# A change to a kernel

A Trainium2 kernel in raw Bass. Each change is traced through the code before it is run; then its result is given, and at the end why.

## The inputs

From the reference program:

~~~python
kernel_name = 'mk_prb_d1_jaxref_r8_17feb4'
~~~

The reference program's inputs, by name, type and shape:

~~~text
L0_attn_x: float32 [4, 512, 256]
L0_attn_W_q: float32 [256, 256]
L0_attn_W_kv: float32 [256, 256]
L0_attn_W_o: float32 [256, 256]
L0_ffn_sw1: float32 [2, 256, 176]
L0_ffn_sb1: float32 [2, 176]
L0_ffn_sw2: float32 [2, 176, 256]
L0_ffn_sb2: float32 [2, 256]
L0_ffn_rw1: float32 [32, 256, 176]
L0_ffn_rb1: float32 [32, 176]
L0_ffn_rw2: float32 [32, 176, 256]
L0_ffn_rb2: float32 [32, 256]
L0_ffn_router_w: float32 [256, 32]
L0_ffn_router_b: float32 [32]
~~~

## The kernel

This version passes the check below. Parts that the changes do not touch are left out, as marked.

~~~python
import numpy as np
from contextlib import ExitStack
import concourse.bass as bass
from concourse import mybir
F32, F16, I32, U16, U8 = mybir.dt.float32, mybir.dt.float16, mybir.dt.int32, mybir.dt.uint16, mybir.dt.uint8
P = 128
B, S, D = 4, 512, 256
TOK = B * S
NT = TOK // P
TB = S // P
KD = D // P
HEADS = 16
HD = D // HEADS
NF = HD // 2
E = 32
NS = 2
EA = E + NS
# ... lines 18 to 22 left out
TABLE = P
NBLK = TABLE - 1
EPS = 1e-5
SC = 16.0
NPROD = 3
GS = 2
NW = EA // GS
assert GS == NS and E % GS == 0
# ... lines 31 to 35 left out
FAR = float(3 << 22)
NONE = -3.0e38
assert (TOK * TOPK + E * (P - 1) + E - TOPK) // P <= NBLK and TABLE % LOAD == 0
C_PIDX = 0
C_TOKID = C_PIDX + 1
C_IDENT = C_TOKID + NT
C_HEADSUM = C_IDENT + P
C_ALL = C_HEADSUM + HEADS
# ... lines 44 to 50 left out
def build(nc, a, out):
# ... lines 52 to 55 left out
    with ctx:
        def sb(name, shape, dt):
            return ctx.enter_context(nc.sbuf_tensor(name, shape, dt))
        def sem(name):
            return ctx.enter_context(nc.semaphore(name))
# ... lines 61 to 63 left out
        XR = sb("XR", [P, NT * D], F32)
# ... lines 65 to 72 left out
        SR = sb("SR", [P, NT * D], F32)
# ... lines 74 to 76 left out
        TR = sb("TR", [P, KD * TOK], F32)
# ... lines 78 to 85 left out
        TE = NT * E
        ROW = E + 2
        prb = cut(TR, 0, TE).rearrange("p (t e) -> p t e", t=NT)
# ... lines 89 to 93 left out
        again = cut(TR, at, TE // 2, F16)
# ... lines 95 to 97 left out
        G1, G2 = GS * KD * HID, GS * 2 * D
        W1 = sb("W1", [P, NW * G1], F32)
        W2 = sb("W2", [P, NW * G2], F32)
        GR = sb("GR", [P, 3 * (G1 + G2)], F32)
        GR_WORDS = 3 * (G1 + G2)
        def raw_first(step):
            slot = step + AHEAD_SLOTS
            return cut(W1, slot * G1, G1) if slot < NW else cut(GR, (slot - NW) * (G1 + G2), G1)
        def raw_second(step):
            slot = step + AHEAD_SLOTS
            words, n = (SH * D, P) if step == NW - 1 else (G2, HC)
            return cut(W2, slot * G2, words, rows=n) if slot < NW else cut(GR, (slot - NW) * (G1 + G2) + G1, words, rows=n)
        w1sh, w1sl = (cut(W1, (NW - 1) * G1 + i * G1 // 2, G1 // 2, F16).rearrange("p (k h) -> p k h", k=KD) for i in range(2))
        w2sh, w2sl = (cut(W2, (NW - 1) * G2 + i * SH * D // 2, SH * D // 2, F16) for i in range(2))
# ... lines 112 to 117 left out
        assert LISTS + 2 * TOPK * D + 4 * S <= (NW - 1) * G1
# ... lines 119 to 137 left out
        ones_s = cut(GR, LASTBUF + TOK // 2, S)
        assert LASTBUF + TOK // 2 + S <= GR_WORDS
        places = [(W1, LISTS), (W1, LISTS + TOPK * D), (GR, TOK // 2), (W2, WHOLE)]
        rows = [cut(*places[r], TOPK * D) for r in range(ROWS)]
        sums = [cut(W1, SPARE + i * D, D) for i in range(2)]
        assert TOK // 2 + TOPK * D <= LASTBUF and WHOLE + TOPK * D <= (NW - 1) * G2
        b2p = [sb(f"b2{h}", [E + NS, D], F16) for h in "hl"]
        aw = [[sb(f"aw{n}{h}", [P, KD, D], F16) for h in "hl"] for n in "qk"]
        bw = [sb(f"bw{h}", [P, NPROD, D], F16) for h in "hl"]
        cf = sb("cf", [P, C_ALL], F32)
        ch = sb("ch", [P, H_ALL], F16)
        rw = sb("rw", [P, KD, E], F32)
        rb = sb("rb", [P, E], F32)
        b1, b1s = (sb(n, [HC, E * 2], F32) for n in ("b1", "b1s"))
        b1sh, b1shs = (sb(n, [P, SH], F32) for n in ("b1sh", "b1shs"))
        b2 = sb("b2", [E + NS, D], F32)
        stats = sb("stats", [P, NT, 6], F32)
        mv = sb("mv", [P, NT, 2], F32)
        std, rstd, rstd1, t16a, t16b = (sb(n, [P, NT], F32) for n in ("std", "rstd", "rstd1", "t16a", "t16b"))
        rwc = sb("rwc", [P, KD, E], F32)
# ... lines 158 to 164 stand in the diff
        slot_h, blk_h = (sb(n, [P, NT, TOPK], F16) for n in ("slot_h", "blk_h"))
        row_of = sb("row_of", [P, NT, TOPK], I32)
        token_of = sb("token_of", [P, TABLE], I32)
        unused = cut(XR, 0, TABLE)
        ebc = sb("ebc", [P, 1], F32)
        experts = sb("experts", [1, TABLE], I32)
        NV = 2 * TB * HEADS
        sv, rv, rvi = (sb(n, [P, NV], F32) for n in ("sv", "rv", "rvi"))
        xs_dram = nc.dram_tensor("xs_dram", [TOK, XROW], U16, kind="Internal").ap()
        y_dram = nc.dram_tensor("y_dram", [NBLK * P, D], F32, kind="Internal").ap()
        ps = [ctx.enter_context(nc.psum_tensor(f"ps{i}", [P, 512], F32)) for i in range(8)]
        ps_x = [ps[i][:, 0:D].bitcast(F16) for i in (0, 1)]
        ps_h = [ps[i][0:HC, 0:2 * P] for i in (2, 3, 6)]
        ps_y = [ps[i][:, 0:D] for i in (4, 5, 7)]
        logits, left = ([ps[at + h][:, 0:NT // 2 * ROW].rearrange("p (t e) -> p t e", e=ROW) for h in range(2)] for at in (4, 0))
        ident32, headsum = cf[:, C_IDENT:C_IDENT + P], cf[:, C_HEADSUM:C_ALL]
        tri, ones16, ident16 = (ch[:, i:i + P] for i in (H_TRI, H_ONES, H_IDENT))
        counting = ch[:, H_COUNT:H_SLOT].rearrange("p (s k) -> p s k", k=TOPK)
        slots = ch[:, H_SLOT:H_NEG]
        minus16 = ch[:, H_NEG:H_ALL]
        s_x = [sem(f"s_x{g}") for g in range(B)]
        s_raw, s_const, s_cf, s_rw = sem("s_raw"), sem("s_const"), sem("s_cf"), sem("s_rw")
        s_sent, s_prod, s_rcp = sem("s_sent"), sem("s_prod"), sem("s_rcp")
        s_one, s_csum, s_rwc, s_again = sem("s_one"), sem("s_csum"), sem("s_rwc"), sem("s_again")
        s_w = [sem(f"s_w{step}") for step in range(NW)]
        s_wh, s_wd = sem("s_wh"), sem("s_wd")
        s_up, s_uh, s_ul = sem("s_up"), sem("s_uh"), sem("s_ul")
        s_ab, s_abs, s_abl = sem("s_ab"), sem("s_abs"), sem("s_abl")
        s_lt, s_lte = sem("s_lt"), sem("s_lte")
        s_xn, s_xh, s_xs, s_xsd = sem("s_xn"), sem("s_xh"), sem("s_xs"), sem("s_xsd")
        s_gs, s_gd, s_xT = sem("s_gs"), sem("s_gd"), sem("s_xT")
        s_d = sem("s_d")
        s_var, s_std, s_ln = sem("s_var"), sem("s_std"), sem("s_ln")
        s_tr, s_xt = sem("s_tr"), sem("s_xt")
        s_log, s_dl, s_exp = sem("s_log"), sem("s_dl"), sem("s_exp")
# ... lines 200 to 202 left out
        s_eb, s_ebr = sem("s_eb"), sem("s_ebr")
        s_lists = sem("s_lists")
        s_bias = sem("s_bias")
        s_hold = sem("s_hold")
        s_g = [sem(f"s_g{r}") for r in range(XRING)]
        s_T, s_X, s_H, s_R, s_C, s_S, s_L, s_Y = (sem("s_" + n) for n in "TXHRCSLY")
        s_yd = [sem(f"s_yd{r}") for r in range(RING)]
        s_acc = sem("s_acc")
        s_r = [sem(f"s_r{r}") for r in range(ROWS)]
        s_row = sem("s_row")
        s_sum, s_add, s_rest = sem("s_sum"), sem("s_add"), sem("s_rest")
        s_gt, s_gtc, s_gtl = sem("s_gt"), sem("s_gtc"), sem("s_gtl")
        s_sp, s_spc = sem("s_sp"), sem("s_spc")
        s_sq, s_nm, s_rt = sem("s_sq"), sem("s_nm"), sem("s_rt")
        s_rv, s_rx, s_ex = sem("s_rv"), sem("s_rx"), sem("s_ex")
        s_p32, s_ph, s_pl = sem("s_p32"), sem("s_ph"), sem("s_pl")
        s_sh, s_shr, s_shh, s_shl = sem("s_sh"), sem("s_shr"), sem("s_shh"), sem("s_shl")
        s_v = sem("s_v")
        s_o = sem("s_o")
        s_out = sem("s_out")
# ... lines 223 to 229 stand in the diff
        N_SMALL = 2 * KD + NPROD
# ... lines 231 to 237 stand in the diff
        def low_done(eng, step):
            if step < PE_STEPS:
                eng.wait_ge(s_ul, 2 * GS * (step + 1))
            else:
                eng.wait_ge(s_wd, 2 * (step + 1 - PE_STEPS))
        def high_done(step):
            return 2 * (step + 1 - PE_STEPS)
        def stored(r):
            return 16 * len(range(r, NBLK, RING))
        def hold(eng, s, value):
            eng.wait_ge(s, value)
            eng.sem_inc(s_hold, 1)
        def small(c):
            return (aw[c // KD], c % KD) if c < 2 * KD else (bw, c - 2 * KD)
        def small_bank(c):
            return ps[(6, 2, 3, 4)[c // 2]][:, c % 2 * D:(c % 2 + 1) * D]
        def unit(u):
            step, part = divmod(u, 2 * GS)
            raw, hi, lo = split(step)[part // GS]
            rows, words = (P, KD * HID) if part < GS else (HC, 2 * D)
            return ps[2 + u % 2][0:rows, 0:words], raw[:, part % GS, :], hi[:, part % GS, :], lo[:, part % GS, :]
        def split(step):
            raw = [raw_first(step), raw_second(step)]
            if step == NW - 1:
                return [(raw[0], cut(W1, step * G1, G1 // 2, F16), cut(W1, step * G1 + G1 // 2, G1 // 2, F16)),
                        (raw[1], w2sh, w2sl)]
            both = [cut(W1, step * G1, G1, F16).rearrange("p (e s n) -> p e s n", e=GS, s=2),
                    cut(W2, step * G2, G2, F16, rows=HC).rearrange("p (e s n) -> p e s n", e=GS, s=2)]
            return [(r.rearrange("p (e n) -> p e n", e=GS), w[:, :, 0, :], w[:, :, 1, :]) for r, w in zip(raw, both)]
# ... lines 267 to 271 left out
        def expert_numbers(engine):
            numbers = []
            def of(blk):
                if blk == len(numbers):
                    numbers.extend(nc.values_load_multi_w_load_instructions(
                        experts[0:1, blk:blk + LOAD], engines=[engine], min_val=0, max_val=E - 1,
                        skip_runtime_bounds_check_because="the table holds the least of a count and E - 1")[1])
                return numbers[blk]
            return of
        def at_byte(t, at, words, dt):
            return t.bitcast(U8)[:, bass.ds(at, words * (4 if dt == F32 else 2))].bitcast(dt)
        with nc.Block() as block:
            @block.sync
            def _(eng):
                for g in range(B):
                    eng.dma_start(xn[:, g * TB:(g + 1) * TB, :],
                                  a["x"][g].rearrange("(t p) d -> p t d", p=P)).then_inc(s_x[g], 16)
                def weights(step):
                    eng.dma_start(raw_first(step), a["w1"][:, step * G1:(step + 1) * G1]).then_inc(s_w[step], 16)
                    eng.dma_start(raw_second(step),
                                  a["w2s"] if step == NW - 1 else a["w2"][:, step * G2:(step + 1) * G2]).then_inc(s_w[step], 16)
                for step in range(PE_STEPS):
                    weights(step)
                for dst, name in zip((*w_raw, f_mat, g_mat), ("wq", "wkv", "woT", "f_mat", "g_mat")):
                    eng.dma_start(dst, a[name]).then_inc(s_raw, 16)
# ... lines 297 to 307 stand in the diff
                                            xs_dram[g * S:(g + 1) * S, 0:2 * D]).then_inc(s_xT, 16)
# ... lines 309 to 314 stand in the diff
                eng.dma_start(acc, a["x"].rearrange("b (t p) d -> p (b t) d", p=P)).then_inc(s_acc, 16)
                with eng.Fori(0, B) as b:
                    for tt in range(TB):
                        t = TB * b + tt
                        hold(eng, s_rest, STORED + TB * b + tt + 1)
                        hold(eng, s_add, TB * b + tt + 1)
                        eng.dma_start(out.rearrange("b s d -> (b s) d")[bass.ds(t * P, P), :],
                                      acc[:, bass.ds(t, 1), :].rearrange("p a d -> p (a d)")).then_inc(s_out, 16)
# ... lines 323 to 340 stand in the diff
                eng.wait_ge(s_lists, 2)
                eng.wait_ge(s_xsd, 16)
                eng.wait_ge(s_gd, 16)
                for blk in range(NBLK):
                    if blk >= XRING:
                        eng.wait_ge(s_Y, blk - XRING + 1)
                    if blk > AHEAD:
                        eng.wait_ge(s_T, blk - AHEAD)
                    eng.indirect_dma_start(
                        out=xg[blk % XRING].bitcast(U16), out_offset=None, in_=xs_dram,
                        in_offset=bass.IndirectOffsetOnAxis(ap=token_of[:, blk:blk + 1], axis=0)).then_inc(s_g[blk % XRING], 16)
                for r in range(RING):
                    eng.wait_ge(s_yd[r], stored(r))
                eng.wait_ge(s_L, NBLK)
                def attention_heard(n):
                    if n == 7:
                        eng.wait_ge(s_nm, 1)
                    elif n == 12:
                        eng.wait_ge(s_ex, 2)
                    elif n == 15:
# ... lines 361 to 404 left out
            def _(eng):
# ... lines 406 to 416 left out
                def unit_high(u):
                    if u % (2 * GS) == 0:
                        eng.wait_ge(s_w[u // (2 * GS)], 32)
                    _, raw, hi, _ = unit(u)
                    eng.activation(hi, raw, ACT.Copy, scale=SC).then_inc(s_uh, 1)
                def unit_low(u):
                    psum, _, _, lo = unit(u)
                    eng.wait_ge(s_up, u + 1)
                    eng.activation(lo, psum, ACT.Copy, scale=SC).then_inc(s_ul, 1)
                def units_split(some):
                    for u in some:
                        unit_high(u)
                        if u >= 1:
                            unit_low(u - 1)
                def small_high(c):
                    w, k = small(c)
                    eng.wait_ge(s_ab, min(c | 1, N_SMALL - 1) + 1)
                    eng.activation(w[0][:, k, :], small_bank(c), ACT.Copy, scale=SC).then_inc(s_abs, 1)
                eng.wait_ge(s_cf, 16)
                eng.activation(warm[:, :], cf[:, C_IDENT:C_IDENT + 1], ACT.Sqrt).then_inc(s_bias, 1)
                def columns_out(c):
                    g, k = c // KD, c % KD
                    eng.wait_ge(s_tr, c + 1)
                    eng.activation(xT32[:, k, g * S:(g + 1) * S], ps[c % 4][:, :], ACT.Copy).then_inc(s_xt, 1)
                def logits_out(g):
                    eng.wait_ge(s_lt, g + 1)
                    eng.activation(log_T[:, g * S:(g + 1) * S], ps[6 + g % 2][0:E, :], ACT.Copy).then_inc(s_lte, 1)
                for g in range(B):
                    for k in range(KD):
                        columns_out(KD * g + k)
                    if 1 <= g < B - 1:
                        logits_out(g - 1)
                eng.wait_ge(s_var, 1)
                eng.activation(std[:, :], t16a[:, :], ACT.Sqrt).then_inc(s_std, 1)
                logits_out(B - 2)
# ... lines 452 to 465 stand in the diff
                def tokens(t):
                    r = t % 3
                    eng.wait_ge(s_oh, 2 * t + 1)
                    if t >= 3:
# ... lines 470 to 486 stand in the diff
                    tokens(t)
                    if t == 2:
                        eng.wait_ge(s_gates, 1)
                        eng.activation(gates_s, gates[:, :, :], ACT.Copy, scale=1.0 / (SC * SC)).then_inc(s_gs, 1)
                        eng.wait_ge(s_gs, 1)
                        eng.dma_start(xs_dram[:, 2 * D:].rearrange("(t p) c -> p t c", p=P),
                                      gates_s.rearrange("p t e -> p (t e)").bitcast(U16).rearrange("p (t e) -> p t e", t=NT)
                                      ).then_inc(s_gd, 16)
                for step in range(PE_STEPS, SOON):
                    high(step)
                def constants_late():
                    low_done(eng, NW - 1)
                    eng.activation(ones_s, ones16[:, 0:1].to_broadcast([P, S]), ACT.Copy).then_inc(s_gtc, 1)
                    eng.activation(gT[0][E:E + NS, :], ones16[E:E + NS, 0:1].to_broadcast([NS, TOK]), ACT.Copy,
                                   scale=SC / NS).then_inc(s_gtc, 1)
                    eng.activation(b2p[0][:, :], b2[:, :], ACT.Copy, scale=SC).then_inc(s_gtc, 1)
                    eng.activation(warm[:, :], cf[:, C_IDENT:C_IDENT + 1], ACT.Sqrt).then_inc(s_bias, 1)
                eng.wait_ge(s_bias, 4)
                eng.wait_ge(s_lists, 2)
                expert = expert_numbers(mybir.EngineType.Activation)
# ... lines 507 to 533 left out
                def spectra_out(b, first=False):
                    if not first:
                        hold(eng, s_v, STEPS * (b - 1) + 5)
                    for c in range(4):
                        dst = (q32, k32)[c // 2][:, c % 2, :]
                        hold(eng, s_sp, 4 * b + c + 1)
                        eng.activation(dst, ps[c][:, :], ACT.Copy, scale=1.0 / (SC * SC)).then_inc(s_spc, 1)
                        hold(eng, s_spc, 4 * b + c + 1)
                        eng.activation(work[c], dst, ACT.Square).then_inc(s_sq, 1)
                def roots(b):
                    hold(eng, s_nm, b + 1)
                    eng.activation(sv[:, :], ps[0][:, 0:NV], ACT.Sqrt).then_inc(s_rt, 1)
                def units(b, chunks):
                    hold(eng, s_shl, SH * b + 1)
                    for c in chunks:
                        n = SHC[c]
                        hold(eng, s_sh, SH * b + c + 1)
                        eng.activation(h32s[0:n, c, :], ps[6 + c % 2][0:n, :], ACT.Relu,
# ... lines 552 to 566 left out
                spectra_out(0, first=True)
# ... lines 568 to 572 left out
                with eng.Fori(0, B - 1) as b:
# ... lines 574 to 580 left out
                products_high(B - 1)
            @block.vector
            def _(eng):
                n_d = [0]
                def own(ins):
                    ins.then_inc(s_d, 1)
                    n_d[0] += 1
                    eng.wait_ge(s_d, n_d[0])
                eng.memset(ones32, 1.0 / D).then_inc(s_one, 1)
                own(eng.memset(ones_e[:, :], 1.0))
                for h in range(2):
                    eng.memset(logits[h][:, :, E:ROW], NONE).then_inc(s_sent, 1)
                for t in range(NT):
                    if t == 2 * TB:
                        eng.wait_ge(s_csum, 1)
                        for k in range(KD):
                            eng.scalar_tensor_tensor(rwc[:, k, :], ps[7][:, 0:E], -1.0, rw[:, k, :],
                                                     ALU.mult, ALU.add).then_inc(s_rwc, 1)
                    eng.wait_ge(s_x[t // TB], 16)
                    eng.bn_stats(stats[:, t, :], xn[:, t, :]).then_inc(s_ln, 1)
                for t in range(NT):
                    eng.wait_ge(s_ln, t + 1)
                    eng.bn_aggr(mv[:, t, :], stats[:, t, :]).then_inc(s_ln, 1)
                eng.wait_ge(s_ln, 2 * NT)
                eng.tensor_scalar(t16a[:, :], mv[:, :, 1], EPS, None, ALU.add).then_inc(s_var, 1)
                eng.wait_ge(s_std, 1)
                own(eng.reciprocal(t16b[:, :], std[:, :]))
                own(eng.tensor_tensor(t16b[:, :], t16b[:, :], t16a[:, :], ALU.mult))
                own(eng.tensor_tensor(t16b[:, :], t16b[:, :], std[:, :], ALU.add))
# ... lines 610 to 620 stand in the diff
                for h in range(2):
                    eng.tensor_tensor(logits[h][:, :, 0:E], logits[h][:, :, 0:E],
                                      rstd1[:, halves[h]].unsqueeze(2).to_broadcast([P, HALF, E]), ALU.mult).then_inc(s_top, 1)
                for h in range(2):
                    eng.wait_ge(s_top, h + 1)
                    eng.tensor_tensor(logits[h][:, :, 0:E], logits[h][:, :, 0:E],
                                      rb[:, :].unsqueeze(1).to_broadcast([P, HALF, E]), ALU.add).then_inc(s_top, 1)
                for t in range(NT):
                    if t % HALF == 0:
                        eng.wait_ge(s_top, 3 + t // HALF)
                    eng.max(m8[:, t, :], logits[t // HALF][:, t % HALF, 0:E]).then_inc(s_top, 1)
                eng.wait_ge(s_top, 4 + NT)
                own(eng.memset(m8[:, :, TOPK:8], NONE))
                for t in range(NT):
                    eng.match_replace(left[t // HALF][:, t % HALF, :], m8[:, t, :], logits[t // HALF][:, t % HALF, :], NONE).then_inc(s_top, 1)
                for h in range(2):
                    eng.wait_ge(s_top, 4 + NT + (h + 1) * HALF)
                    eng.tensor_scalar(mask[:, halves[h], :], left[h][:, :, 0:E], NONE / 2, None, ALU.is_lt).then_inc(s_mask, 1)
                for h in range(2):
                    eng.tensor_tensor(logits[h][:, :, 0:E], logits[h][:, :, 0:E],
                                      m8[:, halves[h], 0:1].to_broadcast([P, HALF, E]), ALU.subtract).then_inc(s_dl, 1)
                def small_low(c):
                    w, k = small(c)
# ... lines 644 to 651 stand in the diff
                below = ps[1][:, :]
# ... lines 653 to 663 stand in the diff
                own(eng.tensor_tensor(below, pos, below, ALU.add))
                own(eng.scalar_tensor_tensor(rank, below.rearrange("p (e t) -> p t e", e=E), 1.0, mask, ALU.add, ALU.mult))
                for t in range(NT):
                    eng.max(posk[:, t, :], rank[:, t, :]).then_inc(s_top, 1)
                eng.wait_ge(s_top, 4 + 3 * NT)
                place = posk[:, :, 0:TOPK]
                blk_f = ps[0][:, 0:NT * TOPK].rearrange("p (t k) -> p t k", t=NT)
                own(eng.tensor_scalar(blk_f, place, -(P / 2 + 0.5), 1.0 / P, ALU.add, ALU.mult))
                own(eng.tensor_scalar(blk_f, blk_f, FAR, FAR, ALU.add, ALU.subtract))
                eng.tensor_scalar(blk_h[:, :, :], blk_f, 1.0, None, ALU.add).then_inc(s_blk, 1)
                eng.scalar_tensor_tensor(slot_h[:, :, :], blk_f, -float(P), place, ALU.mult, ALU.add).then_inc(s_blk, 1)
                for t in range(NT):
                    r = t % 3
                    if t >= 3:
                        eng.wait_ge(s_tab, TOPK * (t - 2))
                    if t == 0:
                        eng.wait_ge(s_xs, NT)
                    eng.wait_ge(s_blk, 1)
                    eng.tensor_tensor(oh_raw[:, r, :, :], counting, blk_h[:, t, :].unsqueeze(1).to_broadcast([P, P, TOPK]),
                                      ALU.is_equal).then_inc(s_oh, 1)
                    eng.wait_ge(s_blk, 2)
                    eng.tensor_tensor(oh_slot[:, r, :, :], counting, slot_h[:, t, :].unsqueeze(1).to_broadcast([P, P, TOPK]),
                                      ALU.is_equal).then_inc(s_oh, 1)
                    if t == 0:
                        eng.wait_ge(s_prod, 1)
                        own(eng.tensor_reduce(t16a[:, :], gates[:, :, :], AX, ALU.add))
                        eng.reciprocal(t16b[:, :], t16a[:, :]).then_inc(s_rcp, 1)
                    elif t == 3:
                        own(eng.tensor_scalar(row_of[:, :, :], place, 1.0, None, ALU.subtract))
                    elif t == 4:
                        own(eng.tensor_scalar(nblk[:, :], cum[:, :], cf[:, C_PIDX:C_PIDX + 1], None, ALU.is_le))
# ... lines 695 to 702 stand in the diff
                eng.scalar_tensor_tensor(token_of[:, :], ps[7][:, 0:TABLE], -1.0, unused, ALU.add, ALU.add).then_inc(s_lists, 1)
                def low(step):
                    eng.wait_ge(s_wh, high_done(step))
                    for raw, w_hi, w_lo in split(step):
                        eng.scalar_tensor_tensor(w_lo, raw, SC, w_hi, ALU.mult, ALU.subtract).then_inc(s_wd, 1)
                def gates_out(n, bank):
                    raw, cols = ps[bank][0:E, D:2 * D], slice(n * 2 * P, (n + 1) * 2 * P)
                    own(eng.tensor_scalar(gT[0][0:E, cols], raw, SC, None, ALU.mult))
                    eng.scalar_tensor_tensor(gT[1][0:E, cols], raw, SC, gT[0][0:E, cols], ALU.mult, ALU.subtract).then_inc(s_gtl, 1)
                def beside(blk):
                    if blk in LOW_AT:
                        low(LOW_AT[blk])
                    if blk == 52:
                        eng.wait_ge(s_gtc, 3)
                        eng.scalar_tensor_tensor(b2p[1][:, :], b2[:, :], SC, b2p[0][:, :], ALU.mult, ALU.subtract).then_inc(s_gtl, 1)
                def tokens_out(blk):
                    eng.wait_ge(s_T, blk + 1)
                    if blk in PIECE_AT:
                        gates_out(PIECE_AT.index(blk), blk % 2)
                    eng.tensor_copy(xgT[:, blk % RING, :, :].rearrange("p c s -> p (c s)"), ps_x[blk % 2]).then_inc(s_X, 1)
# ... lines 723 to 725 left out
                def units_lo(blk):
                    eng.wait_ge(s_C, blk + 1)
                    eng.tensor_tensor(h_lo[:, blk % RING, :, :], h32[:, blk % RING, :, :], h_hi[:, blk % RING, :, :],
                                      ALU.subtract).then_inc(s_S, 1)
# ... lines 730 to 733 left out
                def attention(b):
                    def needs(n):
                        eng.wait_ge(s_v, STEPS * b + n)
                    def inverse_norms(step):
# ... lines 738 to 742 left out
                        if step == 1:
                            eng.tensor_tensor(rv[:, :], rv[:, :], ps[0][:, 0:NV], ALU.mult).then_inc(s_v, 1)
                        elif step == 2:
                            eng.tensor_tensor(rv[:, :], rv[:, :], sv[:, :], ALU.add).then_inc(s_v, 1)
                        else:
                            eng.reciprocal(rvi[:, :], rv[:, :]).then_inc(s_rv, 1)
                    def normalise(step):
                        eng.wait_ge(s_ex, 2 * b + step + 1)
                        if step == 0:
                            ins = eng.tensor_tensor(kn32, k32, ps[1][:, :].unsqueeze(1).to_broadcast([P, 2, S]), ALU.mult)
                        else:
                            ins = eng.scalar_tensor_tensor(qn32, q32, SC, ps[2][:, :].unsqueeze(1).to_broadcast([P, 2, S]),
                                                           ALU.mult, ALU.mult)
                        ins.then_inc(s_v, 1)
                    def sum_over_time(c):
                        needs(4)
                        eng.tensor_tensor_scan(kc32[:, c, :], ones_s, kn32[:, c, :], 0.0, ALU.mult, ALU.add).then_inc(s_v, 1)
                    def products(step):
                        needs(9 if step == 4 else 7)
                        if step < 2:
                            eng.tensor_tensor(work[4 + step], qn32[:, step, :], kc32[:, 1 - step, :], ALU.mult).then_inc(s_v, 1)
                        elif step < 4:
                            c = step - 2
                            eng.tensor_tensor(prod32[:, c, :], qn32[:, c, :], kc32[:, c, :], ALU.mult).then_inc(s_p32, 1)
                        else:
                            eng.tensor_tensor(prod32[:, 2, :], work[4], work[5], ALU.add).then_inc(s_p32, 1)
                    def units_low(c):
                        n = SHC[c]
                        eng.wait_ge(s_shh, SH * b + c + 1)
                        eng.tensor_tensor(hs_lo[0:n, c, bass.ds(b * S, S)], h32s[0:n, c, :], hs_hi[0:n, c, bass.ds(b * S, S)],
                                          ALU.subtract).then_inc(s_shl, 1)
                    def products_low(c):
                        eng.wait_ge(s_ph, NPROD * b + c + 1)
                        eng.tensor_tensor(p_lo[:, c, bass.ds(b * S, S)], prod32[:, c, :], p_hi[:, c, bass.ds(b * S, S)],
                                          ALU.subtract).then_inc(s_pl, 1)
# ... lines 778 to 783 left out
                def rest(t):
# ... lines 785 to 787 left out
                    eng.scalar_tensor_tensor(tile(t), ps[4 + t % 2][:, 0:D], 1.0 / (SC * SC), tile(t),
                                             ALU.mult, ALU.add).then_inc(s_rest, 1)
                def routed(t, count=TOPK):
# ... lines 791 to 793 left out
                    eng.tensor_reduce(sums[t % 2], rows[t % ROWS][:, 0:count * D].rearrange("p (k d) -> p d k", k=count),
                                      AX, ALU.add).then_inc(s_sum, 1)
# ... lines 796 to 798 left out
                    ins = eng.tensor_tensor(tile(t), sums[t % 2], tile(t), ALU.add)
# ... lines 800 to 805 left out
                    eng.tensor_tensor(tile(t), rows[t % ROWS][:, count * D:], tile(t), ALU.add).then_inc(s_add, 1)
# ... lines 807 to 818 left out
                for b in range(B - 1):
# ... lines 820 to 841 left out
            def _(eng):
                eng.sem_inc(s_rest, STORED)
                eng.sem_inc(s_shl, 1)
                def raw_columns(g):
                    eng.wait_ge(s_x[g], 16)
                    for k in range(KD):
# ... lines 848 to 850 left out
                        for tt in range(TB):
                            ins = eng.transpose(ps[c % 4][:, tt * P:(tt + 1) * P], xn[:, g * TB + tt, k * P:(k + 1) * P], ident32)
                        ins.then_inc(s_tr, 1)
                def raw_logits(g):
# ... lines 855 to 857 left out
                    for k in range(KD):
                        ins = eng.matmul(ps[6 + g % 2][0:E, :], rwc[:, k, :], xT32[:, k, g * S:(g + 1) * S],
                                         start=(k == 0), stop=(k == KD - 1))
                    ins.then_inc(s_lt, 1)
                def logits_back(g):
                    eng.wait_ge(s_lte, g + 1)
                    for t in range(g * TB, (g + 1) * TB):
                        ins = eng.transpose(logits[t // (NT // 2)][:, t % (NT // 2), 0:E], log_T[:, t * P:(t + 1) * P], ident32[0:E, 0:E])
                    return ins
                def small_weights(c):
                    if c == N_EARLY:
                        eng.wait_ge(s_ul, UNITS)
                        eng.wait_ge(s_exp, 1)
                    for k in range(KD):
                        if c < 2 * KD:
                            lhs, m, rhs = w_raw[c // KD], c % KD, f_mat
                        else:
                            lhs, m, rhs = g_mat, c - 2 * KD, w_raw[2]
                        ins = eng.matmul(small_bank(c), lhs[:, k, m * P:(m + 1) * P], rhs[:, k, :],
                                         start=(k == 0), stop=(k == KD - 1))
                    ins.then_inc(s_ab, 1)
# ... lines 879 to 882 left out
                for k in range(KD):
                    ins = eng.matmul(ps[7][:, 0:E], ones32, rw[:, k, :], start=(k == 0), stop=(k == KD - 1))
# ... lines 885 to 888 left out
                raw_logits(0)
                raw_columns(2)
                raw_logits(1)
                logits_back(0)
                raw_columns(3)
                raw_logits(2)
                logits_back(1)
                raw_logits(3)
                logits_back(2)
                logits_back(3).then_inc(s_log, 1)
                def unit_product(u):
                    if u >= 2:
                        eng.wait_ge(s_ul, u - 1)
                    if u % (2 * GS) == 0:
                        eng.wait_ge(s_w[u // (2 * GS)], 32)
                    psum, raw, hi, _ = unit(u)
                    n = raw.shape[0]
                    eng.matmul(psum, ident32[0:n, 0:n], raw, start=True, stop=False)
                    eng.wait_ge(s_uh, u + 1)
                    eng.matmul(psum, minus16[0:n, 0:n], hi, start=False, stop=True).then_inc(s_up, 1)
# ... lines 909 to 926 stand in the diff
                    eng.wait_ge(s_tok, t + 1)
                    for k in range(TOPK):
                        eng.matmul(ps[7][:, 0:P], oh_slot[:, r, :, k], oh_blk[:, r, :, k],
# ... lines 930 to 936 stand in the diff
                    if blk >= 2:
                        eng.wait_ge(s_X, blk - 1)
                    for c in range(4):
                        ins = eng.transpose(ps_x[blk % 2][:, c * P:(c + 1) * P], xg[r][:, c * P:(c + 1) * P], ident16)
                    if blk in PIECE_AT:
                        n = PIECE_AT.index(blk)
                        for half in range(2):
                            ins = eng.transpose(ps[blk % 2][0:E, D + half * P:D + (half + 1) * P], gates[:, 2 * n + half, :], ident32)
                    ins.then_inc(s_T, 1)
                expert = expert_numbers(mybir.EngineType.PE)
                def layer1(blk):
                    r = blk % RING
                    at = expert(blk) * (4 * KD * HID)
                    w1 = {(m, k, part): at_byte(W1[:, :], at + 2 * (part * KD * HID + k * HID + m * HC), HC, F16)
                          for m in range(2) for k in range(KD) for part in range(2)}
                    for ap in w1.values():
                        eng.lower_ap(ap, for_matmul_weights=True)
                    eng.wait_ge(s_X, blk + 1)
                    if blk < E and blk % GS == 0:
                        low_done(eng, blk // GS)
# ... lines 957 to 980 left out
                eng.wait_ge(s_lists, 2)
                eng.wait_ge(s_abl, N_SMALL)
                pipeline([(-3, layer2), (0, layer1), (3, transposes)])
                low_done(eng, NW - 1)
                eng.wait_ge(s_gtl, 1 + PIECES)
                eng.wait_ge(s_xT, 16 * B)
                eng.wait_ge(s_R, 2 * NBLK)
                eng.wait_ge(s_Y, NBLK)
                def spectra(b, first=False):
                    if not first:
                        eng.wait_ge(s_rv, b)
                        eng.wait_ge(s_v, STEPS * (b - 1) + 5)
                    for c in range(4):
                        if not first:
# ... lines 995 to 997 left out
                        for k in range(KD):
                            for wp, xp in ((w[0], xT_hi), (w[0], xT_lo), (w[1], xT_hi)):
                                ins = eng.matmul(ps[c][:, :], wp[:, k, m * P:(m + 1) * P], xp[:, k, bass.ds(b * S, S)],
# ... lines 1001 to 1003 left out
                def shared_units(b, chunks, first=False):
                    for c in chunks:
                        if not (first and c < 2):
# ... lines 1007 to 1009 left out
                        for k in range(KD):
                            for wp, xp in ((w1sh, xT_hi), (w1sh, xT_lo), (w1sl, xT_hi)):
                                ins = eng.matmul(ps[6 + c % 2][0:SHC[c], :], wp[:, k, units], xp[:, k, bass.ds(b * S, S)],
# ... lines 1013 to 1015 left out
                def norms(b):
                    eng.wait_ge(s_sq, 4 * b + 4)
                    for n in range(2):
                        for tt in range(TB):
                            at = (n * TB + tt) * HEADS
                            for c in range(2):
                                ins = eng.matmul(ps[0][:, at:at + HEADS], work[2 * n + c][:, tt * P:(tt + 1) * P], headsum,
                                                 start=(c == 0), stop=(c == 1))
                    ins.then_inc(s_nm, 1)
                def spread(b):
                    for j, n in enumerate((1, 0)):
                        eng.wait_ge(s_rx, 2 * b + j + 1)
                        for tt in range(TB):
                            ins = eng.transpose(ps[1 + j][:, tt * P:(tt + 1) * P], rvx[:, n, tt * P:(tt + 1) * P], ident32)
                        ins.then_inc(s_ex, 1)
                def second_layers(b, tiles):
                    eng.wait_ge(s_pl, NPROD * b + NPROD)
                    eng.wait_ge(s_shl, SH * b + SH + 1)
                    for tt in tiles:
# ... lines 1035 to 1042 left out
                        for j, (lhs, rhs) in enumerate(parts):
                            ins = eng.matmul(ps[4 + tt % 2][:, 0:D], lhs, rhs, start=(j == 0), stop=(j == len(parts) - 1))
                        ins.then_inc(s_o, 1)
                for b in range(2):
                    spectra(b, first=b == 0)
                    shared_units(b, (0, 1), first=b == 0)
# ... lines 1049 to 1063 left out
                with eng.Fori(0, B - 2) as b:
                    batch(b)
                batch(B - 2, last=True)
                second_layers(B - 1, range(TB))
# ... lines 1068 to 1100 left out
def kernel(**inputs):
# ... lines 1102 to 1125 left out
    out = nc.dram_tensor("out", (B, S, D), F32, kind="ExternalOutput").ap()
# ... lines 1127 to 1129 left out
~~~

## The check

Each version is built for the chip and then run in the instruction-level simulator with its race detector on. The run must end, and the outputs must be finite and agree with the reference within bounds. A version can fail by a data race, a semaphore race, a deadlock, NaN or inf, wrong values, a read of memory that it has not written, or a refusal by the build. The simulator fills memory that was never written with NaN and refuses most reads of bytes that still belong to an earlier tile.

## Change 1, to the kernel above

~~~diff
--- before.py
+++ after.py
@@ -158,7 +158,7 @@
         warm = sb("warm", [P, 1], F32)
         gates = sb("gates", [P, NT, E], F32)
         m8 = sb("m8", [P, NT, 8], F32)
-        cnt, nblk, cum, first = (sb(n, [P, E], F32) for n in ("cnt", "nblk", "cum", "first"))
+        nblk, cum, first = (sb(n, [P, E], F32) for n in ("nblk", "cum", "first"))
         ones_e = sb("ones_e", [P, E], F32)
         posk = sb("posk", [P, NT, 8], F32)
         blk_f = sb("blk_f", [P, NT, TOPK], F32)
@@ -223,7 +223,7 @@
         AHEAD = 4
         PIECES = NT // 2
         PIECE_AT = [56 + 7 * n for n in range(PIECES)]
-        XT_AT = [6 + 8 * g for g in range(B)]
+        XT_AT = [18 + 7 * g for g in range(B)]
         STEPS = 9
         STORED = 2
         N_RAW, N_CONST = 5, 6
@@ -231,7 +231,8 @@
         PE_STEPS, SOON = 2, 4
         UNITS = 2 * GS * PE_STEPS
         N_EARLY = 2
-        FIRST_LOADS = 9
+        FIRST_LOADS, EARLY_LOADS = 9, 12
+        LOAD_AT = {3 * n: EARLY_LOADS + n for n in range(NW - EARLY_LOADS)}
         LOW_AT = {1 + 23 * n // 10: SOON + n for n in range(NW - SOON)}
         HIGH_AT = {max(0, blk - 2): step for blk, step in LOW_AT.items()}
         assert all(blk < GS * step for blk, step in LOW_AT.items()) and len(HIGH_AT) == NW - SOON
@@ -297,11 +298,10 @@
                 for step in range(PE_STEPS, FIRST_LOADS):
                     weights(step)
                 eng.wait_ge(s_gd, 16)
-                for step in range(FIRST_LOADS, NW - 1):
+                for step in range(FIRST_LOADS, EARLY_LOADS):
                     weights(step)
                 eng.wait_ge(s_csum, 1)
                 eng.wait_ge(s_ab, N_SMALL)
-                weights(NW - 1)
                 eng.wait_ge(s_xsd, 16)
                 def xT_out(g):
                     eng.dma_start_transpose(xT[:, :, g * S:(g + 1) * S].bitcast(U16),
@@ -309,6 +309,8 @@
                 for blk in range(NBLK):
                     if blk in XT_AT:
                         xT_out(XT_AT.index(blk))
+                    if blk in LOAD_AT:
+                        weights(LOAD_AT[blk])
                     eng.wait_ge(s_Y, blk + 1)
                     eng.dma_start(y_dram[blk * P:(blk + 1) * P, :], yb[:, blk % RING, :]).then_inc(s_yd[blk % RING], 16)
                 eng.wait_ge(s_L, NBLK)
@@ -323,18 +325,22 @@
                 eng.wait_ge(s_out, 16 * NT)
             @block.gpsimd
             def _(eng):
-                eng.wait_ge(s_xn, NT)
-                for g in range(B):
+                def rows_low(g):
                     t = slice(g * TB, (g + 1) * TB)
                     eng.wait_ge(s_xh, g + 1)
                     eng.tensor_tensor(xs[:, t, 1, :], xn[:, t, :], xs[:, t, 0, :], ALU.subtract).then_inc(s_xs, TB)
-                    if g == 0:
-                        eng.wait_ge(s_log, 1)
-                        eng.memset(again, 1.0).then_inc(s_again, 1)
-                        eng.wait_ge(s_again, 1)
-                        eng.memset(again.rearrange("p (e t) -> p e t", e=E)[:, :, 0], 0.0).then_inc(s_again, 1)
+                eng.wait_ge(s_xn, NT // 2)
+                eng.wait_ge(s_log, 1)
+                eng.memset(again, 1.0).then_inc(s_again, 1)
+                eng.wait_ge(s_again, 1)
+                eng.memset(again.rearrange("p (e t) -> p e t", e=E)[:, :, 0], 0.0).then_inc(s_again, 1)
+                rows_low(0)
+                rows_low(1)
+                eng.wait_ge(s_xn, NT)
                 eng.wait_ge(s_exp, 2)
                 eng.tensor_tensor(gates[:, :, :], prb[:, :, :], mask, ALU.mult).then_inc(s_prod, 1)
+                rows_low(2)
+                rows_low(3)
                 eng.wait_ge(s_rcp, 1)
                 eng.tensor_tensor(gates[:, :, :], gates[:, :, :], t16b[:, :].unsqueeze(2).to_broadcast([P, NT, E]),
                                   ALU.mult).then_inc(s_gates, 1)
@@ -452,14 +458,22 @@
                 logits_out(B - 1)
                 eng.wait_ge(s_bias, 1)
                 eng.activation(warm[:, :], cf[:, C_IDENT:C_IDENT + 1], ACT.Exp).then_inc(s_bias, 1)
-                for g in range(B):
+                def rows_high(g):
                     t = slice(g * TB, (g + 1) * TB)
                     eng.wait_ge(s_xn, (g + 1) * TB)
                     eng.activation(xs[:, t, 0, :], xn[:, t, :], ACT.Copy).then_inc(s_xh, 1)
-                    if g == 0:
-                        eng.wait_ge(s_log, 1)
-                    if g < GS:
-                        units_split(range(2 * g, 2 * g + 2))
+                HALF = NT // 2
+                rows_high(0)
+                eng.wait_ge(s_log, 1)
+                units_split(range(2))
+                rows_high(1)
+                units_split(range(2, 2 * GS))
+                for h in range(2):
+                    eng.wait_ge(s_dl, h + 1)
+                    eng.activation(prb[:, h * HALF:(h + 1) * HALF, :], logits[h][:, :, 0:E], ACT.Exp).then_inc(s_exp, 1)
+                unit_low(2 * GS - 1)
+                rows_high(2)
+                rows_high(3)
                 eng.wait_ge(s_const, 16 * N_CONST)
                 eng.activation(b1s[:, :], b1[:, :], ACT.Copy, scale=SC).then_inc(s_bias, 1)
                 eng.activation(b1shs[:, :], b1sh[:, :], ACT.Copy, scale=SC / NS).then_inc(s_bias, 1)
@@ -470,17 +484,16 @@
                         eng.wait_ge(s_tab, TOPK * (t - 2))
                     eng.activation(oh_blk[:, r, :, :], oh_raw[:, r, :, :], ACT.Copy,
                                    scale=cf[:, C_TOKID + t:C_TOKID + t + 1]).then_inc(s_tok, 1)
-                HALF = NT // 2
                 for c in range(N_EARLY):
                     small_high(c)
-                for h in range(2):
-                    eng.wait_ge(s_dl, h + 1)
-                    eng.activation(prb[:, h * HALF:(h + 1) * HALF, :], logits[h][:, :, 0:E], ACT.Exp).then_inc(s_exp, 1)
+                for u in range(2 * GS, UNITS):
+                    unit_high(u)
+                    if u > 2 * GS:
+                        unit_low(u - 1)
+                unit_low(UNITS - 1)
                 eng.wait_ge(s_xs, NT)
                 eng.dma_start(xs_dram[:, 0:2 * D].rearrange("(t p) c -> p t c", p=P),
                               xs.rearrange("p t h d -> p t (h d)").bitcast(U16)).then_inc(s_xsd, 16)
-                units_split(range(2 * GS, UNITS))
-                unit_low(UNITS - 1)
                 for c in range(N_EARLY, N_SMALL):
                     small_high(c)
                 for t in range(NT):
@@ -610,11 +623,13 @@
                 own(eng.reciprocal(rstd[:, :], t16b[:, :]))
                 own(eng.tensor_scalar(rstd1[:, :], rstd[:, :], 2.0, None, ALU.mult))
                 own(eng.tensor_scalar(rstd[:, :], rstd[:, :], 2.0 * SC, None, ALU.mult))
-                for t in range(NT):
+                def normalised(t):
                     eng.wait_ge(s_tr, KD * (t // TB + 1))
                     eng.tensor_scalar(xn[:, t, :], xn[:, t, :], mv[:, t, 0:1], rstd[:, t:t + 1],
                                       ALU.subtract, ALU.mult).then_inc(s_xn, 1)
                 HALF = NT // 2
+                for t in range(HALF):
+                    normalised(t)
                 halves = [slice(h * HALF, (h + 1) * HALF) for h in range(2)]
                 eng.wait_ge(s_log, 1)
                 eng.wait_ge(s_const, 16 * N_CONST)
@@ -644,8 +659,8 @@
                     eng.wait_ge(s_abs, min(c | 1, N_SMALL - 1) + 1)
                     eng.scalar_tensor_tensor(w[1][:, k, :], small_bank(c), SC, w[0][:, k, :],
                                              ALU.mult, ALU.subtract).then_inc(s_abl, 1)
-                for c in range(N_EARLY):
-                    small_low(c)
+                for t in range(HALF, NT):
+                    normalised(t)
                 eng.wait_ge(s_cnt, 1)
                 eng.wait_ge(s_again, 2)
                 upto = ps[0][:, :]
@@ -653,11 +668,12 @@
                 upto_et = upto.rearrange("p (e t) -> p e t", e=E)
                 eng.wait_ge(s_mask, 2)
                 own(eng.tensor_tensor_scan(upto, again, upto, 0.0, ALU.mult, ALU.add))
-                own(eng.tensor_scalar(nblk[:, :], upto_et[:, :, NT - 1], P / 2 - 0.5, 1.0 / P, ALU.add, ALU.mult))
-                own(eng.tensor_scalar(nblk[:, :], nblk[:, :], FAR, None, ALU.add))
-                own(eng.tensor_scalar(nblk[:, :], nblk[:, :], FAR, 1.0, ALU.subtract, ALU.max))
-                own(eng.tensor_tensor_scan(cum[:, :], ones_e[:, :], nblk[:, :], 0.0, ALU.mult, ALU.add))
-                own(eng.tensor_tensor(first[:, :], cum[:, :], nblk[:, :], ALU.subtract))
+                nblk_p = ps[5][:, D + E:D + 2 * E]
+                own(eng.tensor_scalar(nblk_p, upto_et[:, :, NT - 1], P / 2 - 0.5, 1.0 / P, ALU.add, ALU.mult))
+                own(eng.tensor_scalar(nblk_p, nblk_p, FAR, None, ALU.add))
+                own(eng.tensor_scalar(nblk_p, nblk_p, FAR, 1.0, ALU.subtract, ALU.max))
+                own(eng.tensor_tensor_scan(cum[:, :], ones_e[:, :], nblk_p, 0.0, ALU.mult, ALU.add))
+                own(eng.tensor_tensor(first[:, :], cum[:, :], nblk_p, ALU.subtract))
                 own(eng.scalar_tensor_tensor(pos.rearrange("p (e t) -> p e t", e=E), first[:, :].unsqueeze(2).to_broadcast([P, E, NT]),
                                              float(P), upto_et, ALU.mult, ALU.add))
                 eng.wait_ge(s_cnt, 2)
@@ -695,8 +711,8 @@
                         own(eng.tensor_reduce(first[:, 0:1], nblk[:, :], AX, ALU.add))
                         eng.tensor_scalar(ebc[:, :], first[:, 0:1], float(E - 1), None, ALU.min).then_inc(s_eb, 1)
                 eng.wait_ge(s_ebr, 1)
-                eng.tensor_copy(experts[:, :], ps[6][0:1, 0:TABLE]).then_inc(s_lists, 1)
-                for c in range(N_EARLY, N_SMALL):
+                eng.tensor_copy(experts[:, :], ps[5][0:1, D + P:D + P + TABLE]).then_inc(s_lists, 1)
+                for c in range(N_SMALL):
                     small_low(c)
                 eng.wait_ge(s_tab, NT * TOPK)
                 own(eng.tensor_scalar(unused, ps[7][:, 0:TABLE], 0.0, cf[:, C_TOKID:C_TOKID + 1], ALU.is_equal, ALU.mult))
@@ -909,18 +925,17 @@
                 eng.wait_ge(s_const, 16 * N_CONST)
                 for u in range(2 * GS):
                     unit_product(u)
-                eng.wait_ge(s_raw, 16 * N_RAW)
-                for c in range(N_EARLY):
-                    small_weights(c)
                 eng.wait_ge(s_mask, 2)
                 mask_et = mask.rearrange("p t e -> p e t")
                 eng.matmul(ps[0][:, :], ones16, mask_et, start=True, stop=True).then_inc(s_cnt, 1)
                 eng.matmul(ps[1][:, :], tri, mask_et, start=True, stop=True).then_inc(s_cnt, 1)
+                eng.wait_ge(s_raw, 16 * N_RAW)
+                for c in range(N_EARLY):
+                    small_weights(c)
                 for u in range(2 * GS, UNITS):
                     unit_product(u)
                 for c in range(N_EARLY, N_SMALL):
                     small_weights(c)
-                eng.wait_ge(s_abl, N_EARLY)
                 for t in range(NT):
                     r = t % 3
                     eng.wait_ge(s_oh, 2 * (t + 1))
@@ -930,7 +945,7 @@
                                    start=(t == 0 and k == 0), stop=(t == NT - 1 and k == TOPK - 1)).then_inc(s_tab, 1)
                     if t == NT - 4:
                         eng.wait_ge(s_eb, 1)
-                        eng.matmul(ps[6][0:1, 0:TABLE], ebc[:, :], ident32, start=True, stop=True).then_inc(s_ebr, 1)
+                        eng.matmul(ps[5][0:1, D + P:D + P + TABLE], ebc[:, :], ident32, start=True, stop=True).then_inc(s_ebr, 1)
                 def transposes(blk):
                     r = blk % XRING
                     eng.wait_ge(s_g[r], 16 * (blk // XRING + 1))
~~~

### Trace

1. The hunks, in order.
- H1 drops the SBUF tensor `cnt`.
- H2 moves `XT_AT` to blocks 18, 25, 32, 39.
- H3 adds `EARLY_LOADS` = 12 and `LOAD_AT`.
- H4 and H5 (sync): steps 12 to 16 of `weights` move into the block loop; they touch `s_w`, `W1`, `W2`, `GR`.
- H6 (gpsimd): the `again` memsets go first; the `gates` product now sits between `rows_low(1)` and `rows_low(2)`; `s_xn`, `s_xh`, `s_xs`, `s_exp`.
- H7 and H8 (scalar): the two `Exp` move ahead of `unit_low(3)`, `rows_high(2)`, `rows_high(3)` and `small_high(0..1)`; the `xs_dram` store moves behind units 4 to 7.
- H9 and H10 (vector): `normalised` is split into tiles 0..7 and 8..15; the early `small_low` calls go.
- H11: `nblk` arithmetic moves to `ps[5]` columns 288:320.
- H12: `experts` is read from `ps[5]` columns 384:512; `small_low(0..6)` all run late.
- H13 (tensor): `small_weights(0..1)` move behind the `s_cnt` matmuls; `wait_ge(s_abl, N_EARLY)` goes.
- H14: the `ebc` matmul writes `ps[5][0:1, 384:512]`.

2. Numbers. NT = 16, HALF = 8, NW = 17, UNITS = 8, N_SMALL = 7. `LOAD_AT` = {0:12, 3:13, 6:14, 9:15, 12:16}. `LOW_AT` maps step 12 to block 19, 13 to 21, 14 to 24, 15 to 26, 16 to 28. `logits[0]` is `ps[4]`, `logits[1]` is `ps[5]`, each columns 0:272 (8 × 34). `small_bank` gives `ps[6]` for c = 0, 1, `ps[2]` for 2, 3, `ps[3]` for 4, 5, `ps[4]` for 6.

3. H1. The old lines of the diff already use `nblk` and `upto_et`; no printed line names `cnt`. `nblk` is still written at `t == 4` by `tensor_scalar(nblk, cum, ..., is_le)` before `tensor_reduce` reads it, so it has a writer.

4. H3 to H5, deadlock? Sync issues `weights(12)` before `wait_ge(s_Y, 1)` and `weights(16)` after `s_Y` ≥ 12. Step 16 is first wanted near block 26 (`HIGH_AT`), step 12 near block 17, so blocks 0..12 need none of them. Each `s_w[step]` still gets two increments of 16. The body of `high` is left out, as is `AHEAD_SLOTS`. The loads come later in sync order than before, behind the same waits `s_gd`, `s_csum`, `s_ab` ≥ 7, so their destinations are free at least as surely. A raw slot `step + AHEAD_SLOTS` below `NW` is later overwritten by `high` of a later step, after `low(step)` in block order; that spacing is unchanged. `XT_AT` is later, and `wait_ge(s_xT, 16 * B)` comes after the pipeline.

5. H6 to H10, cycle among engines? Vector: `normalised(0..7)` gives `s_xn` = 8. Scalar `rows_high(0)` needs 4, `rows_high(1)` needs 8. `units_split(0..3)` needs `s_up` ≤ 3 from `unit_product`, which needs `s_uh` and `s_ul` ≥ u − 1: interleaved, met. `Exp` needs `s_dl`, which vector gives before `normalised(8..15)`. `rows_high(2)`, `(3)` then get `s_xn` 12, 16. Gpsimd reaches `s_xs` = 16 after `rows_low(3)`, needing `s_xh` = 4; vector waits `s_xs` ≥ 16 at `t == 0`, after everything it owes. `s_prod` precedes `s_rcp`. No cycle here.

6. Mask and `prb` on gpsimd. The product waits `s_exp` ≥ 2 and `s_xn` ≥ 16. `Exp(h)` waits `s_dl`, issued on vector behind the mask writes; `s_xn` = 16 comes later still on the same queue, which the Trainium skill (PSUM — Partial Sum Buffer) gives as strict FIFO. `again` and `prb` lie in `TR`, written after `s_log` ≥ 1, directly or through `s_dl`.

7. H13, `ps[6]`. `small_weights(0..1)` write it after `logits_back(3)`, which waited `s_lte` ≥ 4. `small_high(0)` waits `s_ab` ≥ 2; `small_low(0)` waits `s_abs` ≥ 2. The next tensor write to `ps[6]` is `layer1`, behind `wait_ge(s_abl, N_SMALL)`. The removed `s_abl` wait guarded the `ebc` matmul into `ps[6]`, which has moved. Did it also guard `ps[7]`? Its vector reader (`rwc`) precedes `s_oh` on vector, so `wait_ge(s_oh, 2)` covers it. Keeping the old wait would deadlock; it is gone.

8. `ps[2]`, `ps[3]`. `unit_product(4)` waits `s_ul` ≥ 3, `unit_product(5)` waits `s_ul` ≥ 4, given by `unit_low(3)` after the `Exp`. Scalar order is `unit_high(4)`, `unit_high(5)`, `unit_low(4)`, … `unit_low(7)`; `s_ul` counts in unit order up to 8. `small_weights(2)` waits `s_ul` ≥ 8. `small_weights(6)` into `ps[4]` follows `s_exp` ≥ 1, so `Exp(0)` has left the bank.

9. H11, `nblk_p`. Columns 288:320 lie outside `logits[1]` (0:272) and outside 384:512. The first instruction writes it, fp32, before any read. Operand rule: the Trainium skill (PSUM — Partial Sum Buffer) allows a vector instruction one tensor input from PSUM. First line: `upto_et` only. Scan: `ones_e` in SBUF, `nblk_p` in PSUM. Subtract: `cum` in SBUF, `nblk_p` in PSUM. All legal.

10. Who else uses bank `ps[5]` then? Scalar `Exp(1)` reads `logits[1][:, :, 0:E]` on all 128 partitions and raises `s_exp` to 2. It waits `s_dl` ≥ 2. Is the vector write to `nblk_p` ordered after it? Vector waits between the `s_dl` increments and that write:
- `normalised(8..15)`: `s_tr`, raised by tensor long before.
- `s_cnt` ≥ 1: the matmul follows `unit_product(0..3)` and `s_mask` ≥ 2. `unit_product(3)` waits `s_ul` ≥ 2 and `s_uh` ≥ 4. `unit_high(3)` is issued in `units_split(range(2, 4))`, before both `Exp`.
- `s_again` ≥ 2: gpsimd, behind `s_xn` ≥ 8 and `s_log` only.
- `s_mask` ≥ 2 and `s_d`: vector's own.
One line between the two vector hunks, `below = ps[1][:, :]`, has no wait. None of these passes through `s_exp` or any scalar instruction after `Exp(1)`.

11. The reverse order? `Exp(1)` waits only `s_dl` ≥ 2, raised before the write. So the scalar read of `ps[5]` and the five vector accesses to `nblk_p` are unordered. The bytes are disjoint, but the Trainium skill (PSUM — Partial Sum Buffer) states that two engines on one bank and quadrant collide even at disjoint columns, and that the guard must be by bank. In the old code vector touched only `ps[0]`, `ps[1]` and SBUF `nblk` at this point. This is a bank conflict that nothing orders. In time the eight `normalised` calls and the scan lie between, so an overlap is not certain, but scalar can be held at `unit_low(2)` or `Exp(0)`.

12. H12, H14. The matmul waits `s_eb`, raised on vector after `s_prod` ≥ 1, which follows `s_exp` ≥ 2 and the `nblk_p` work. Its `start=True` clears bits only, and nothing accumulates in `ps[5]` then. The copy waits `s_ebr` and reads the 128 columns just written. `layer2` reaches `ps[5]` after `s_lists` ≥ 2. This pair is ordered.

13. The `xs_dram` store still waits `s_xs` ≥ 16 and precedes `small_high(2)`; sync waits `s_ab` ≥ 7 then `s_xsd`, both reachable. Vector's writes to `oh_raw` come behind `s_xs` only; where those buffers are cut is left out.

14. Weighing. Counts, operands and first writes close. One fault stands on the printed lines: the vector write to `nblk_p` in `ps[5]` has no semaphore path from scalar `Exp(1)`, which reads the same bank. The missing order holds on every schedule, though a detector going by bytes or by actual overlap could miss it. The forecast is a data race as a PSUM bank conflict on `ps[5]`.

Verdict before the run: it fails with a data race (chance of passing: 33 in 100).

### Result

The version failed with a data race.

~~~text
PsumBankConflict: PSUM bank conflict (core 0): DVE WRITE(ps5) and the earlier Activation READ(ps5) both use PSUM bank 5, partitions 0-31, and nothing orders them: the earlier instruction is Activation instruction #34 and engine DVE is only synchronized with Activation instructions through #31.
Prior Instruction I-1472 : ACT Activation wait:S[s_dl]>=2 out=[dt.float32@TR_set+256:[[4096, 128], [1, 256]]] in=[dt.float32@ps5_set:[[512, 128], [34, 8], [1, 32]], 0, 1, 0] func=ActivationFunctionType.Exp  update:S[s_exp]++1
Current Instruction I-4315 : DVE TensorScalarPtr wait:S[s_d]>=9 out=[dt.float32@ps5_set+288:[[512, 128], [1, 32]]] in=[dt.float32@ps0_set+15:[[512, 128], [16, 32]], 63.5, 0.0078125] op0=AluOpType.add reverse0=False op1=AluOpType.mult reverse1=False apply_transpose=False is_tensor_scalar_addr=False is_scalar_tensor_tensor=False is_tensor_tensor_scan=False negate_second_output=False  update:S[s_d]++1
~~~

## Trying a fix

Steps 10 and 11 found this fault. Activation #34, waiting `s_dl` >= 2, is `Exp(1)` reading `ps[5]`; the DVE write at `ps5_set+288` is the first `nblk_p` line, with DVE synchronized only through #31. A repair can order that bank access after `s_exp` = 2; one wait serves all five lines.

~~~diff
--- before.py
+++ after.py
@@ -670,4 +670,5 @@
                 own(eng.tensor_tensor_scan(upto, again, upto, 0.0, ALU.mult, ALU.add))
                 nblk_p = ps[5][:, D + E:D + 2 * E]
+                eng.wait_ge(s_exp, 2)
                 own(eng.tensor_scalar(nblk_p, upto_et[:, :, NT - 1], P / 2 - 0.5, 1.0 / P, ALU.add, ALU.mult))
                 own(eng.tensor_scalar(nblk_p, nblk_p, FAR, None, ALU.add))
~~~

The wait puts both `Exp` reads before the first `nblk_p` write; the later tensor write to `ps[5]` already waits `s_eb`. Scalar reaches `s_exp` = 2 with `s_xn` >= 8, `s_dl` >= 2 and the first unit products, all supplied before vector stops, so no cycle appears. `s_exp` has just two increments. The remaining risk is a hidden fault in the moved weight loads or transposes, whose buffers rest partly on left-out lines. Chance of passing: 85 in 100.

The patched version passed the check.

The pass confirms that `wait_ge(s_exp, 2)` closes the reported conflict and brings no deadlock; the patched version was not run on a chip. It cures the fault: scalar's `Exp(1)` read of `ps[5]` now precedes vector's first `nblk_p` write there. It gives up the overlap of the second `Exp` with the `nblk_p` arithmetic. Going back to SBUF `nblk` would also serve, but would take back that part of the change. The moved loads and transposes passed only together with the rest.

## Why change 1 failed

The deciding rule is in the Trainium skill (PSUM — Partial Sum Buffer): two engines in one bank and quadrant must be ordered, even at disjoint columns. Before the change the SBUF tensor `nblk` held these values, so vector stayed out of the bank that `Exp` was reading. A chip is harmed when the two overlap in time, with a collision error and wrong data; how often is not run.

The trace in hindsight. Steps 10 and 11 decided it, with the right pair and cause.

Step 1 is false in "the two `Exp` move ahead of `unit_low(3)`": the old code already issued `unit_low(3)` after them, inside `units_split(range(2 * GS, UNITS))`. Step 11 is false in "touched only `ps[0]`, `ps[1]` and SBUF `nblk`": the old lines also used `cum`, `first`, `pos`, `again` and `ones_e`. Step 4 is false in "behind the same waits": in the old code only step 16 stood behind `s_csum` and `s_ab`, while steps 12 to 15 stood behind `s_gd` alone; the new order only adds waits, so its conclusion stands. Step 13 is false in "come behind `s_xs` only": the writes to `oh_raw` also wait `s_blk` >= 1 and, from tile 3 on, `s_tab`.

The result settles step 14's doubt: for two engines in one PSUM bank and quadrant the detector goes by bank and by missing order, not by bytes. Step 4 (`high`, `AHEAD_SLOTS`), step 7 (the bank of `layer1`), step 12 (`layer2`) and step 13 (`oh_raw`) rested partly on left-out lines. The trace named no second fault, and the patched version showed none in the check.

To carry over. When a change moves scratch values into free columns of a PSUM bank, list every other engine's accesses to that bank in the same quadrants, and find a semaphore path that orders each of them before or after the new accesses. Disjoint addresses within one bank and quadrant do not keep two engines apart.
